# A change to a kernel

A Trainium2 kernel in raw Bass. Each change is traced through the code before it is run; then its result is given, and at the end why.

## The inputs

From the reference program:

~~~python
kernel_name = 'mk_decoder_preln_d1_seqx_r4_d7a771'
~~~

The reference program's inputs, by name, type and shape:

~~~text
x: float32 [8, 256, 256]
ctx_1024: float32 [8, 256, 256]
mask_Bx1x1xS2_ik0: int32 [8, 1, 1, 256]
L0_attn_Wq: float32 [256, 256]
L0_attn_bq: float32 [256]
L0_attn_Wk: float32 [256, 256]
L0_attn_bk: float32 [256]
L0_attn_Wv: float32 [256, 256]
L0_attn_bv: float32 [256]
L0_attn_Wo: float32 [256, 256]
L0_attn_bo: float32 [256]
L0_xattn_W_fc: float32 [256, 256]
L0_ffn_router_w: float32 [8, 256]
L0_ffn_router_b: float32 [8]
L0_ffn_lang_w: float32 [4, 256]
L0_ffn_lang_b: float32 [4]
L0_ffn_w1: float32 [8, 256, 1024]
L0_ffn_b1: float32 [8, 1024]
L0_ffn_w2: float32 [8, 1024, 256]
L0_ffn_b2: float32 [8, 256]
~~~

## The kernel

This version passes the check below. Parts that the changes do not touch are left out, as marked.

~~~python
# ... lines 1 to 5 stand in the diff
F32 = mybir.dt.float32
BF16 = mybir.dt.bfloat16
I32 = mybir.dt.int32
U32 = mybir.dt.uint32
ALU = mybir.AluOpType
ACT = mybir.ActivationFunctionType
AXX = mybir.AxisListType.X
P = 128
B, S, D = 8, 256, 256
H, HD = 16, 16
T = S // P
KC = D // P
NT = B * T
PARTS = 3
Q_PARTS = (0, 0, 0, 1, 1, 2)
K_PARTS = (0, 1, 2, 0, 1, 0)
STACK = 6 * HD
MASK0 = STACK
MAX0 = STACK + PARTS
# ... lines 25 to 37 stand in the diff
        part = (rest.view(np.uint32) & np.uint32(0xFFFF0000)).view(np.float32)
        out.append(float(part[0]))
        rest = rest - part
    return out
class Steps:
    def __init__(self, sem, per_pass, credit=0, by=1):
        self.sem, self.per_pass, self.credit, self.by, self.k = sem, per_pass, credit, by, 0
    def start(self):
        self.k = 0
    def end(self):
        if self.k != self.per_pass: print("COUNT", self.sem.name, self.k, self.per_pass)
    def done(self, instruction):
        self.k += 1
        instruction.then_inc(self.sem, self.by)
        return self.k
    def wait(self, engine, n, k=None):
        k = self.k if k is None else k
        engine.wait_ge(self.sem, (n * self.per_pass + k) * self.by + self.credit)
    def hold(self, engine, n, k=None, idle=None):
# ... lines 57 to 66 stand in the diff
            nc.vector.sem_inc(s.sem, 1)
    def start(self):
        self.unit = 0
        for s in self.full + self.free:
            s.start()
# ... lines 72 to 81 stand in the diff
    def take(self, engine, n, i):
# ... lines 83 to 88 stand in the diff
        dve.done(v.bn_stats(st["bn"][:, t, :], src[:, t, :]))
    dve.hold(v, n, idle=st["idle"])
    for t in range(T):
        dve.done(v.bn_aggr(st["mv"][:, t, :], st["bn"][:, t, :]))
    dve.wait(v, n)
    var, y, w = st["var"][:, :], st["rstd"][:, :], st["tmp"][:, :]
    dve.done(v.tensor_scalar(var, st["mv"][:, :, 1], EPS, None, ALU.add))
    dve.wait(v, n)
    dve.done(v.tensor_scalar(w.bitcast(I32), var.bitcast(I32), 1, None, ALU.logical_shift_right))
    dve.wait(v, n)
    dve.done(v.tensor_scalar(y.bitcast(I32), w.bitcast(I32), -1, float(RSQRT_MAGIC), ALU.mult, ALU.add))
    for _ in range(3):
        dve.wait(v, n)
        dve.done(v.tensor_tensor(w, y, y, ALU.mult))
        dve.wait(v, n)
        dve.done(v.scalar_tensor_tensor(out=w, in0=w, scalar=-0.5, in1=var, op0=ALU.mult, op1=ALU.mult))
        dve.wait(v, n)
        dve.done(v.scalar_tensor_tensor(out=y, in0=w, scalar=1.5, in1=y, op0=ALU.add, op1=ALU.mult))
    dve.wait(v, n)
    for t in range(T):
        k = dve.done(v.tensor_scalar(dst[:, t, :], src[:, t, :], st["mv"][:, t, 0:1], y[:, t:t + 1],
# ... lines 110 to 176 stand in the diff
        order = (Q_PARTS, K_PARTS)
        def block(w, b):
            return dst[w][:, :, b * HD:(b + 1) * HD]
# ... lines 180 to 347 stand in the diff
    cos, sin = [], []
    for at in (position // 16, position % 16):
        freq = at.astype(np.float32)[:, None] * inv
        cos += [np.cos(freq), np.cos(freq)]
        s = np.concatenate([np.sin(freq), np.sin(freq)], axis=1)
        s[:, 0::2] *= -1
        sin.append(s)
    return np.concatenate(cos + sin, axis=1).astype(np.float32)
def build(nc, x, ctx_in, mask, wq, bq, wk, bk, wv, bv, wo, bo, w_fc, router_w, router_b, lang_w, lang_b,
          w1, b1, w2, b2, rope, out):
    v, act, pe, pool, sp = nc.vector, nc.scalar, nc.tensor, nc.gpsimd, nc.sync
    rows = nc.dram_tensor("rows", [NT * P + P, D], F32, kind="Internal").ap()
    with ExitStack() as whole:
        def sb(name, shape, dt=F32, scope=whole):
            return scope.enter_context(nc.sbuf_tensor(name, shape, dt))
        def sem(name):
            return whole.enter_context(nc.semaphore(name))
        ident, identb = sb("ident", [P, P]), sb("identb", [P, P], BF16)
# ... lines 366 to 369 left out
        s_const, s_setup = Steps(sem("const"), 0), Steps(sem("setup"), 0)
        s_x0, s_x, s_ctx, s_small, s_w1, s_zero = (sem(f"load_{w}") for w in
                                                   ("x0", "x", "ctx", "small", "w1", "zero"))
        stored = Steps(sem("stored"), 2, by=16)
        attention = ExitStack()
        wqkv = sb("wqkv", [P, KC, 3 * D], scope=attention)
# ... lines 376 to 379 left out
        r_sb = sb("r_sb", [P, KC, E + L], scope=attention)
        r_bias = sb("r_bias", [P, E + L], scope=attention)
        bias_qkv = sb("bias_qkv", [P, 3 * D], scope=attention)
        bias_o = sb("bias_o", [P, D], scope=attention)
        table = sb("table", [P, T, 2, 8], scope=attention)
        cx = sb("cx", [P, T, D], scope=attention)
        mask_in = sb("mask_in", [NT, P], I32, scope=attention)
        mask_f = sb("mask_f", [NT, P], scope=attention)
        keep = sb("keep", [P, NT], scope=attention)
        keep_n = sb("keep_n", [P, T], scope=attention)
# ... lines 390 to 395 stand in the diff
        x_bias = sb("x_bias", [P, T, D], scope=attention)
        zeros = sb("zeros", [P, D], scope=attention)
        x_t = x.rearrange("b (t p) d -> p (b t) d", p=P)
        out_t = out[0:NT * P, :].rearrange("(t p) d -> p t d", p=P)
        rows_t = rows[0:NT * P, :].rearrange("(t p) d -> p t d", p=P)
        c_t = ctx_in.rearrange("b (t p) d -> p (b t) d", p=P)
        ctx_load = Steps(s_ctx, 1, by=16)
        sp.dma_start(xs[:, 0:T, :], x_t[:, 0:T, :]).then_inc(s_x0, 16)
        for i, w in enumerate((wq, wk, wv)):
            sp.dma_start(wqkv[:, :, i * D:(i + 1) * D], w.rearrange("(c p) n -> p c n", p=P)).then_inc(s_small, 16)
        small = 3
        for i, b_ in enumerate((bq, bk, bv)):
            sp.dma_start(bias_qkv[:, i * D:(i + 1) * D],
                         b_.rearrange("(a d) -> a d", a=1).broadcast_to([P, D])).then_inc(s_small, 16)
        sp.dma_start(table[:, :, :, :], rope.rearrange("(t p) (a d) -> p t a d", p=P, a=2)).then_inc(s_small, 16)
        sp.dma_start(bias_o[:, :], bo.rearrange("(a d) -> a d", a=1).broadcast_to([P, D])).then_inc(s_small, 16)
        sp.dma_start(r_bias[:, 0:E], router_b.rearrange("(a d) -> a d", a=1).broadcast_to([P, E])).then_inc(s_small, 16)
        sp.dma_start(r_bias[:, E:E + L], lang_b.rearrange("(a d) -> a d", a=1).broadcast_to([P, L])).then_inc(s_small, 16)
        sp.dma_start(wo_sb[:, :, :], wo.rearrange("(c p) n -> p c n", p=P)).then_inc(s_small, 16)
        sp.dma_start(fc_in[:, :, :], w_fc.rearrange("(c p) n -> p c n", p=P)).then_inc(s_small, 16)
        sp.dma_start(r_in[0:E, :], router_w).then_inc(s_small, 16)
        sp.dma_start(r_in[E:E + L, :], lang_w).then_inc(s_small, 16)
        sp.dma_start(mask_in[:, :], mask.rearrange("b a c (t p) -> (b a c t) p", p=P)).then_inc(s_small, 16)
        small += 3 + 9
        sp.dma_start(xs[:, T:NT, :], x_t[:, T:NT, :]).then_inc(s_x, 16)
        for e in range(E):
            sp.dma_start(w1_sb[0][:, e, :], w1[e, 0:P, :]).then_inc(s_w1, 16)
        s_const.done(pool.memset(ident[:, :], 0.0))
        s_const.done(pool.memset(upper[:, :], 1.0))
        s_const.wait(pool, 0)
        s_const.done(pool.affine_select(out=ident[:, :], in_=ident[:, :], compare_op=ALU.not_equal, fill=1.0,
                                        base=0, pattern=[[-1, P]], channel_multiplier=1))
        s_const.done(pool.affine_select(out=upper[:, :], in_=upper[:, :], compare_op=ALU.is_gt, fill=0.0,
                                        base=0, pattern=[[1, P]], channel_multiplier=-1))
        s_const.wait(pool, 0)
# ... lines 431 to 447 stand in the diff
            for k in range(KC):
                last = pe.transpose(bank[:, (c * KC + k) * P:(c * KC + k + 1) * P], fc_in[:, k, c * P:(c + 1) * P], ident[:, :])
        s_setup.done(last)
        s_setup.wait(v, 0)
        s_setup.done(v.tensor_copy(fc_sb[:, :, :].rearrange("p c n -> p (c n)"), bank))
        v.wait_ge(s_small, 16 * small)
# ... lines 454 to 463 left out
        s_setup.wait(v, 0)
        for a, part in enumerate(bf16_parts(NEG)):
            s_setup.done(v.tensor_scalar(neg[:, :, a], drop[:, :], part, None, ALU.mult))
        for engine in (v, act, pe, pool):
            s_setup.wait(engine, 0)
# ... lines 469 to 611 stand in the diff
        experts(nc, whole, sem, out, rows, logits, ident, upper, ones, w1_sb, s_w1, s_zero, w1, w2, b1, b2)
def route(nc, sb, sem, logits, upper, ones, bank):
    v, pe, pool, act = nc.vector, nc.tensor, nc.gpsimd, nc.scalar
    step = Steps(sem("route"), 0)
    def on(engine, instruction):
        step.done(instruction)
        step.wait(engine, 0)
    def tile(name, *shape, dt=F32):
        return sb(f"route_{name}", [P, *shape], dt)
    def last(ap, width):
# ... lines 622 to 630 left out
    index_i, index = tile("index_i", N_TILES, dt=I32), tile("index", N_TILES)
# ... lines 632 to 669 left out
    step.wait(pe, 0)
    chosen = work2[:, :, :].rearrange("p t e -> p (t e)")
    before, total = bank[:, 0:NT * E], bank[:, NT * E:2 * NT * E]
# ... lines 673 to 698 left out
    end = ends[1]
# ... lines 700 to 714 left out
    rest = work[:, :, :].rearrange("p t e -> p e t")
# ... lines 716 to 732 left out
def experts(nc, whole, sem, out, rows, logits, ident, upper, ones, w1_sb, s_w1, s_zero, w1, w2, b1, b2):
    v, act, pe, pool, sp = nc.vector, nc.scalar, nc.tensor, nc.gpsimd, nc.sync
    def sb(name, shape, dt=F32):
        return whole.enter_context(nc.sbuf_tensor(name, shape, dt))
    s_b, s_w1b, s_w2, s_b2 = (sem(f"load_{w}") for w in ("b1", "w1b", "w2", "b2"))
# ... lines 738 to 741 left out
    sp.wait_ge(s_zero, 16 * 2)
    sp.dma_start(b1_in[:, :], b1.rearrange("e (c p) -> (e c) p", p=P)).then_inc(s_b, 16)
    for e in range(E):
        sp.dma_start(w1_sb[1][:, e, :], w1[e, P:2 * P, :]).then_inc(s_w1b, 16)
    for e in range(E):
        sp.dma_start(w2_sb[:, e, :, :], w2[e].rearrange("(c p) d -> p c d", p=P)).then_inc(s_w2, 16)
    for e in range(E):
        sp.dma_start(b2_sb[:, e, :], b2[e:e + 1, :].broadcast_to([P, D])).then_inc(s_b2, 16)
    psum = whole.enter_context(nc.psum_tensor("experts_psum", [P, 7, BANK], F32))
# ... lines 751 to 755 left out
    step, place, facts, tile_expert, start, slot, lane = route(nc, sb, sem, logits, upper, ones, y_bank)
# ... lines 757 to 770 left out
    idle = sem("idle_tiles")
# ... lines 772 to 774 left out
    def after(engine, steps, j):
# ... lines 776 to 788 left out
    def fact(j):
# ... lines 790 to 792 left out
        for t in range(NT):
            last = pe.matmul(fact_bank[:, 0:3 + PARTS], hit[:, t, :],
# ... lines 795 to 818 left out
    def turn_x(j):
        after(pe, s_gather, j)
        after(pe, s_moved_x, j - 1)
        for c in range(KC):
            last = pe.transpose(x_bank[:, c * P:(c + 1) * P], x_rows[:, c * P:(c + 1) * P], ident[:, :])
# ... lines 824 to 831 left out
        for half in range(F // BANK):
# ... lines 833 to 879 left out
    for engine in (v, act, pe, pool):
# ... lines 881 to 885 left out
        for what, ahead in ((fact, 3), (turn_h, 0), (hits, 4), (up_layer, 1), (gather, 3), (turn_x, 2),
                            (down_layer, 0)):
# ... lines 888 to 918 left out
~~~

## The check

Each version is built for the chip and then run in the instruction-level simulator with its race detector on. The run must end, and the outputs must be finite and agree with the reference within bounds. A version can fail by a data race, a semaphore race, a deadlock, NaN or inf, wrong values, a read of memory that it has not written, or a refusal by the build. The simulator fills memory that was never written with NaN and refuses most reads of bytes that still belong to an earlier tile.

## Change 1, to the kernel above

~~~diff
--- before.py
+++ after.py
@@ -1,5 +1,4 @@
 from contextlib import ExitStack
-from itertools import chain
 import numpy as np
 import concourse.bass as bass
 from concourse import mybir
@@ -25,13 +24,16 @@
 ROWS = STACK + 2 * PARTS
 VW = 32
 BANK = 512
-MAX_PARTS = 5
+MAX_PARTS = 9
 NEG = -1e20
 EPS = 1e-5
 E, L, TOPK, F = 8, 4, 2, 1024
 FC = F // P
 N_TILES = (NT * P * TOPK - E) // P + E
 RSQRT_MAGIC = 0x5F3759DF
+COST = {"norm": 4.5, "turn": 1.3, "qk": 1.8, "rope": 3.0, "round": 0.8, "rest": 1.2, "again": 1.2, "stack": 0.7,
+        "max": 0.65, "max_parts": 1.0, "max_turn": 0.6, "max_dma": 3.5, "v": 0.9, "head": 1.1, "o_move": 0.9,
+        "normal": 1.1, "project": 2.0, "keys": 4.0, "lag_self": 7.0, "lag_cross": 14.0}
 def bf16_parts(value):
     rest, out = np.array([value], np.float32), []
     for _ in range(PARTS):
@@ -57,10 +59,10 @@
         self.wait(engine, n, k)
         engine.sem_inc(idle, 1)
 class Slots:
-    def __init__(self, full, free, banks, fills_per_pass):
-        per_pass = [(fills_per_pass + 1) // 2, fills_per_pass // 2]
-        self.full = [Steps(s, k) for s, k in zip(full, per_pass)]
-        self.free = [Steps(s, k, credit=1) for s, k in zip(free, per_pass)]
+    def __init__(self, sem, name, banks, fills_per_pass):
+        per_pass = [len(range(i, fills_per_pass, len(banks))) for i in range(len(banks))]
+        self.full = [Steps(sem(f"{name}_full{i}"), k) for i, k in enumerate(per_pass)]
+        self.free = [Steps(sem(f"{name}_free{i}"), k, credit=1) for i, k in enumerate(per_pass)]
         self.banks, self.unit = banks, 0
     def prime(self, nc):
         for s in self.free:
@@ -72,10 +74,10 @@
     def end(self):
         for s in self.full + self.free:
             s.end()
-    def fill(self, pe, n):
-        i = self.unit % 2
+    def fill(self, pe, n, after=()):
+        i = self.unit % len(self.banks)
         self.unit += 1
-        self.free[i].wait(pe, n)
+        wait_all(pe, n, [(self.free[i], self.free[i].k), *after])
         return i, self.banks[i]
     def filled(self, i, instruction):
         self.full[i].done(instruction)
@@ -83,6 +85,26 @@
         self.full[i].wait(engine, n)
     def taken(self, i, instruction):
         return self.free[i], self.free[i].done(instruction)
+class Stage:
+    def __init__(self, sem, name, banks, counts):
+        self.slots = Slots(sem, name, banks, counts["fills"])
+        self.dve, self.act, self.pool = (Steps(sem(f"{name}_{w}"), counts[w]) for w in ("dve", "act", "pool"))
+        self.all = [self.slots, self.dve, self.act, self.pool]
+    def start(self):
+        for s in self.all:
+            s.start()
+    def end(self):
+        for s in self.all:
+            s.end()
+def wait_all(engine, n, steps):
+    latest = {}
+    for counter, k in steps:
+        latest[counter] = max(k, latest.get(counter, 0))
+    for step in latest.items():
+        wait_for(engine, n, step)
+def wait_for(engine, n, step):
+    if not (isinstance(n, int) and n < 0):
+        step[0].wait(engine, n, step[1])
 def layer_norm(nc, n, dve, src, dst, st):
     v = nc.vector
     for t in range(T):
@@ -110,67 +132,62 @@
                                      ALU.subtract, ALU.mult))
     return k
 class Attention:
-    def __init__(self, nc, ctx, name, ident, identb, scale, steps):
+    def __init__(self, nc, ctx, name, ident, identb, scale, front, back):
         self.nc, self.name, self.scale, self.ident, self.identb = nc, name, scale, ident, identb
         def sb(what, shape, dt=F32):
             return ctx.enter_context(nc.sbuf_tensor(f"{name}_{what}", shape, dt))
         def sem(what):
             return ctx.enter_context(nc.semaphore(f"{name}_{what}"))
         self.psum = ctx.enter_context(nc.psum_tensor(f"{name}_psum", [P, 4, BANK], F32))
-        self.slots = Slots([sem("full0"), sem("full1")], [sem("free0"), sem("free1")],
-                           [self.psum[:, 0, :], self.psum[:, 1, :]], steps["fills"])
-        self.o_psum = self.psum[:, 2:4, :]
-        self.dve = Steps(sem("dve"), steps["dve"])
-        self.act = Steps(sem("act"), steps["act"])
-        self.pool = Steps(sem("pool"), steps["pool"])
+        self.front = Stage(sem, "front", [self.psum[:, 0, :]], front)
+        self.back = Stage(sem, "back", [self.psum[:, 1, :], self.psum[:, 2, :]], back)
+        self.o_psum = self.psum[:, 3, :]
         self.pv = Steps(sem("pv"), H)
-        self.max_dma = Steps(sem("max_dma"), PARTS, by=16)
-        self.all = [self.slots, self.dve, self.act, self.pool, self.pv, self.max_dma]
-        self.stats = {"bn": sb("bn", [P, T, 6]), "mv": sb("mv", [P, T, 2]), "var": sb("var", [P, T]),
-                      "rstd": sb("rstd", [P, T]), "tmp": sb("tmp", [P, T]), "idle": sem("idle_dve")}
-        self.idle_pool = sem("idle_pool")
+        self.max_dma = [Steps(sem(f"max_dma{i}"), PARTS, by=16) for i in range(2)]
+        self.back.all += [self.pv] + self.max_dma
+        self.idle = {w: sem(f"idle_{w}") for w in ("dve", "pool")}
+        def stats(w):
+            return {"bn": sb(f"bn{w}", [P, T, 6]), "mv": sb(f"mv{w}", [P, T, 2]), "var": sb(f"var{w}", [P, T]),
+                    "rstd": sb(f"rstd{w}", [P, T]), "tmp": sb(f"tmp{w}", [P, T]), "idle": self.idle["dve"]}
+        self.stats, self.stats_out = stats(0), stats(1)
         self.xn = sb("xn", [P, T, D])
-        self.xnT = sb("xnT", [P, KC, T, P])
         self.rest = sb("rest", [P, 2, T, D])
         self.parts = [sb(f"parts_{w}", [P, T, H, ROWS], BF16) for w in "qk"]
         self.stack = [sb(f"stack_{w}", [ROWS, H, T, P], BF16) for w in "qk"]
         self.v = sb("v", [P, T, H, VW])
         self.neg_max = sb("neg_max", [P, T, H])
         self.max_rest = sb("max_rest", [P, T, H])
-        self.max_parts = sb("max_parts", [P, T, MAX_PARTS, H], BF16)
-        self.maxT = sb("maxT", [PARTS * H, T, P], BF16)
+        self.max_parts = sb("max_parts", [P, 2, T, MAX_PARTS, H // 2], BF16)
+        self.maxT = sb("maxT", [PARTS * H // 2, 2, T, P], BF16)
         self.p = sb("p", [P, 2, BANK])
-        self.oT = self.rest[:, :, :, :].rearrange("p w t d -> p (w t) d")
+        self.oT = sb("oT", [P, 4, S])
         self.rden = sb("rden", [P, T, H])
-        self.ctx, self.ctxT = self.xn, self.xnT
+        self.ctx = sb("ctx", [P, T, D])
+        self.ctxT = sb("ctxT", [P, KC, T, P])
+        self.split_done = self.stacked = self.v_done = self.out_done = None
     def setup(self, count):
         nc = self.nc
         q, k = self.parts
-        count.done(nc.gpsimd.memset(self.max_parts[:, :, :, :], 0.0))
+        count.done(nc.gpsimd.memset(self.max_parts[:, :, :, :, :], 0.0))
         for what, value in ((q[:, :, :, MASK0:MAX0], 1.0), (q[:, :, :, MAX0:ROWS], 0.0),
                             (k[:, :, :, MASK0:MAX0], 0.0), (k[:, :, :, MAX0:ROWS], 1.0),
                             (self.v[:, :, :, HD:HD + 1], 1.0), (self.v[:, :, :, HD + 1:VW], 0.0)):
             count.done(nc.gpsimd.memset(what, value))
-    def start(self):
-        for s in self.all:
-            s.start()
-    def end(self):
-        for s in self.all:
-            s.end()
-    def turn_rows(self, n, rows, turned, ready):
+    def turn_rows(self, n, stage, rows, turned, before=()):
         nc = self.nc
-        ready(nc.tensor)
-        i, bank = self.slots.fill(nc.tensor, n)
+        i, bank = stage.slots.fill(nc.tensor, n)
         for c in range(KC):
             for t in range(T):
                 last = nc.tensor.transpose(bank[:, (c * T + t) * P:(c * T + t + 1) * P],
                                            rows[:, t, c * P:(c + 1) * P], self.ident)
-        self.slots.filled(i, last)
-        self.slots.take(nc.scalar, n, i)
-        copy = nc.scalar.copy(turned.rearrange("p c t q -> p (c t q)"), bank)
-        return self.slots.taken(i, copy)
+        stage.slots.filled(i, last)
+        for m, step in before:
+            wait_for(nc.scalar, m, step)
+        stage.slots.take(nc.scalar, n, i)
+        copy = nc.scalar.copy(turned[:, :, :, :].rearrange("p c t q -> p (c t q)"), bank)
+        return stage.slots.taken(i, copy)
     def split(self, n, q, k):
-        nc, dve, act = self.nc, self.dve, self.act
+        nc, dve, act = self.nc, self.front.dve, self.front.act
         src = [q.rearrange("p t (h d) -> p (t h) d", d=HD), k.rearrange("p t (h d) -> p (t h) d", d=HD)]
         rest = [self.rest[:, w].rearrange("p t (h d) -> p (t h) d", d=HD) for w in range(2)]
         dst = [x.rearrange("p t h r -> p (t h) r") for x in self.parts]
@@ -180,168 +197,185 @@
         def again(w, part):
             at = [b for b in range(6) if order[w][b] == part]
             blocks = dst[w][:, :, 0:STACK].rearrange("p g (b d) -> p g b d", d=HD)
-            dve.done(nc.vector.tensor_copy(
+            return dve.done(nc.vector.tensor_copy(
                 blocks[:, :, at[1]:at[-1] + 1:at[-1] - at[-2], :],
                 blocks[:, :, at[0]:at[0] + 1, :].broadcast_to([P, T * H, len(at) - 1, HD])))
         def rounded(w, part, src):
             return act.done(nc.scalar.copy(block(w, order[w].index(part)), src))
+        for engine in (nc.scalar, nc.vector):
+            wait_all(engine, n - 1, self.stacked or ())
         k_part = [rounded(w, 0, src[w]) for w in range(2)]
-        yield 0.8
+        yield COST["round"]
         for w in range(2):
             act.wait(nc.vector, n, k_part[w])
             k_rest = dve.done(nc.vector.tensor_tensor(rest[w], src[w], block(w, order[w].index(0)), ALU.subtract))
             dve.wait(nc.scalar, n, k_rest)
             k_part[w] = rounded(w, 1, rest[w])
-        yield 1.2
+        yield COST["rest"]
         for w in range(2):
             again(w, 0)
-        yield 1.5
+        yield COST["again"]
         for w in range(2):
             act.wait(nc.vector, n, k_part[w])
             dve.done(nc.vector.tensor_tensor(block(w, order[w].index(2)), rest[w],
                                              block(w, order[w].index(1)), ALU.subtract))
-        yield 1.2
+        yield COST["rest"]
         for w in range(2):
-            again(w, 1)
-        self.split_done = dve.k
-        yield 1.0
-    def stacks(self, n):
-        nc = self.nc
-        self.dve.wait(nc.tensor, n, self.split_done)
-        for g in range(4):
+            k_last = again(w, 1)
+        self.split_done = (dve, k_last)
+        yield COST["again"]
+    def stack_and_max(self, n, half):
+        nc, v, pe = self.nc, self.nc.vector, self.nc.tensor
+        slots, dve = self.back.slots, self.back.dve
+        qs, ks = self.stack
+        stacked = {}
+        wait_for(pe, n, self.split_done)
+        for g in (2 * half, 2 * half + 1):
             for w in range(2):
-                i, bank = self.slots.fill(nc.tensor, n)
+                i, bank = slots.fill(pe, n)
                 turned = bank.bitcast(BF16)
                 for j in range(4):
                     for t in range(T):
-                        last = nc.tensor.transpose(turned[0:ROWS, (j * T + t) * P:(j * T + t + 1) * P],
-                                                   self.parts[w][:, t, 4 * g + j, :], self.identb)
-                self.slots.filled(i, last)
-                engine = nc.scalar if w else nc.vector
-                self.slots.take(engine, n, i)
-                copy = nc.scalar.copy if w else nc.vector.tensor_copy
+                        last = pe.transpose(turned[0:ROWS, (j * T + t) * P:(j * T + t + 1) * P],
+                                            self.parts[w][:, t, 4 * g + j, :], self.identb)
+                slots.filled(i, last)
+                engine = nc.scalar if w else v
+                slots.take(engine, n, i)
+                copy = nc.scalar.copy if w else v.tensor_copy
                 out = self.stack[w][:, 4 * g:4 * g + 4].rearrange("r h t p -> r (h t p)")
-                self.slots.taken(i, copy(out, turned[0:ROWS, :]))
-                yield 0.7
-    def maxima(self, n):
-        nc, dve, v, pe = self.nc, self.dve, self.nc.vector, self.nc.tensor
-        qs, ks = self.stack
-        for s in self.slots.free:
-            s.wait(pe, n)
-        for h in range(H):
-            i, bank = self.slots.fill(pe, n)
+                stacked[g, w] = slots.taken(i, copy(out, turned[0:ROWS, :]))
+                yield COST["stack"]
+        self.stacked = [stacked[g, 0], stacked[g, 1]]
+        heads, maxima = range(half * H // 2, (half + 1) * H // 2), []
+        for h in heads:
+            i, bank = slots.fill(pe, n, [stacked[h // 4, w] for w in range(2)] if h % 4 == 0 else ())
             for t in range(T):
                 last = pe.matmul(bank[:, t * S:(t + 1) * S], qs[0:MAX0, h, t, :],
                                  ks[0:MAX0, h].rearrange("r t p -> r (t p)"), start=True, stop=True)
-            self.slots.filled(i, last)
-            self.slots.take(v, n, i)
-            _, k = self.slots.taken(i, v.tensor_reduce(self.neg_max[:, :, h:h + 1],
-                                                       bank.rearrange("p (t k) -> p t k", t=T),
-                                                       AXX, ALU.max, negate=True))
-            yield 0.65
-        for s in self.slots.free:
-            s.wait(v, n)
-        mp = self.max_parts
-        dve.done(v.tensor_copy(mp[:, :, 0, :], self.neg_max[:, :, :]))
+            slots.filled(i, last)
+            slots.take(v, n, i)
+            maxed = slots.taken(i, v.tensor_reduce(self.neg_max[:, :, h:h + 1],
+                                                   bank.rearrange("p (t k) -> p t k", t=T),
+                                                   AXX, ALU.max, negate=True))
+            maxima.append(maxed)
+            yield COST["max"]
+        mp = self.max_parts[:, half]
+        neg_max, rest = (x[:, :, heads[0]:heads[-1] + 1] for x in (self.neg_max, self.max_rest))
+        wait_all(v, n, maxima)
+        dve.done(v.tensor_copy(mp[:, :, 0, :], neg_max))
         dve.wait(v, n)
-        dve.done(v.tensor_tensor(self.max_rest[:, :, :], self.neg_max[:, :, :], mp[:, :, 0, :], ALU.subtract))
+        dve.done(v.tensor_tensor(rest, neg_max, mp[:, :, 0, :], ALU.subtract))
         dve.wait(v, n)
-        dve.done(v.tensor_copy(mp[:, :, 1, :], self.max_rest[:, :, :]))
+        dve.done(v.tensor_copy(mp[:, :, 1, :], rest))
         dve.wait(v, n)
-        k = dve.done(v.tensor_tensor(mp[:, :, 2, :], self.max_rest[:, :, :], mp[:, :, 1, :], ALU.subtract))
-        yield 1.2
+        k = dve.done(v.tensor_tensor(mp[:, :, 2, :], rest, mp[:, :, 1, :], ALU.subtract))
+        yield COST["max_parts"]
         dve.wait(pe, n, k)
-        i, bank = self.slots.fill(pe, n)
+        i, bank = slots.fill(pe, n)
         turned = bank.bitcast(BF16)
         for t in range(T):
-            last = pe.transpose(turned[0:MAX_PARTS * H, t * P:(t + 1) * P],
+            last = pe.transpose(turned[0:MAX_PARTS * H // 2, t * P:(t + 1) * P],
                                 mp[:, t].rearrange("p a h -> p (a h)"), self.identb)
-        self.slots.filled(i, last)
-        self.slots.take(v, n, i)
-        free, k = self.slots.taken(i, v.tensor_copy(self.maxT[:, :, :].rearrange("r t p -> r (t p)"),
-                                                    turned[0:PARTS * H, 0:S]))
-        free.wait(nc.sync, n, k)
+        slots.filled(i, last)
+        slots.take(v, n, i)
+        written = slots.taken(i, v.tensor_copy(self.maxT[:, half].rearrange("r t p -> r (t p)"),
+                                               turned[0:PARTS * H // 2, 0:S]))
+        wait_for(nc.sync, n, written)
         for a in range(PARTS):
-            self.max_dma.done(nc.sync.dma_start(qs[MAX0 + a:MAX0 + a + 1],
-                                                self.maxT[a * H:(a + 1) * H, :, :]))
-        yield 4.0
-    def softmax_values(self, n, v_ready):
+            self.max_dma[half].done(nc.sync.dma_start(qs[MAX0 + a:MAX0 + a + 1, heads[0]:heads[-1] + 1],
+                                                      self.maxT[a * H // 2:(a + 1) * H // 2, half]))
+        yield COST["max_turn"]
+    def softmax_values(self, n, half, lag=0.0):
         nc, pe, act = self.nc, self.nc.tensor, self.nc.scalar
+        slots = self.back.slots
         qs, ks = self.stack
         exp_done = {}
+        heads = range(half * H // 2, (half + 1) * H // 2)
+        yield lag
         def scores(h):
-            i, bank = self.slots.fill(pe, n)
+            i, bank = slots.fill(pe, n)
             for t in range(T):
                 last = pe.matmul(bank[:, t * S:(t + 1) * S], ks[:, h, t, :],
                                  qs[:, h].rearrange("r t p -> r (t p)"), start=True, stop=True)
-            self.slots.filled(i, last)
-            self.slots.take(act, n, i)
+            slots.filled(i, last)
+            slots.take(act, n, i)
             if h >= 2:
                 self.pv.wait(act, n, h - 1)
-            exp_done[h] = self.slots.taken(i, act.activation(self.p[:, h % 2, :], bank, ACT.Exp,
-                                                             scale=self.scale))
+            exp_done[h] = slots.taken(i, act.activation(self.p[:, h % 2, :], bank, ACT.Exp, scale=self.scale))
         def values(h):
-            free, k = exp_done[h]
-            free.wait(pe, n, k)
+            wait_for(pe, n, exp_done[h])
+            if half and h == heads[0]:
+                wait_for(pe, n, self.o_moved)
+            if h == heads[0]:
+                wait_all(pe, n, self.v_done)
             g, j = h // 4, h % 4
-            out = self.o_psum[32 * j:32 * j + 32, g // 2, (g % 2) * S:(g % 2 + 1) * S]
+            out = self.o_psum[32 * j:32 * j + 32, (g % 2) * S:(g % 2 + 1) * S]
             for t in range(T):
                 last = pe.matmul(out, self.v[:, t, h, :], self.p[:, h % 2, t * S:(t + 1) * S],
                                  start=(t == 0), stop=(t == T - 1))
             self.pv.done(last)
-        self.max_dma.wait(pe, n)
-        v_ready(pe)
-        for h in range(H + 1):
-            if h < H:
+        self.max_dma[half].wait(pe, n, PARTS)
+        for h in list(heads) + [heads[-1] + 1]:
+            if h in heads:
                 scores(h)
-            if h >= 1:
+            if h > heads[0]:
                 values(h - 1)
-            yield 1.1
+            yield COST["head"]
+        self.pv.wait(nc.vector, n, heads[-1] + 1)
+        k = self.back.dve.done(nc.vector.tensor_copy(
+            self.oT[:, 2 * half:2 * half + 2, :].rearrange("p g s -> p (g s)"), self.o_psum))
+        self.o_moved = (self.back.dve, k)
+        yield COST["o_move"] if half else 0.0
     def outputs(self, n, weight):
-        nc, pe, v, act, dve = self.nc, self.nc.tensor, self.nc.vector, self.nc.scalar, self.dve
-        flat = self.oT[:, :, :].rearrange("p g s -> p (g s)")
-        self.pv.wait(v, n)
-        k_dve = dve.done(v.tensor_copy(flat[:, 0:BANK], self.o_psum[:, 0, :]))
-        self.pv.wait(act, n)
-        k_act = self.act.done(act.copy(flat[:, BANK:2 * BANK], self.o_psum[:, 1, :]))
-        dve.wait(pe, n, k_dve)
-        yield 1.2
-        self.act.wait(pe, n, k_act)
+        nc, pe, v = self.nc, self.nc.tensor, self.nc.vector
+        slots, dve = self.back.slots, self.back.dve
+        wait_for(pe, n, self.o_moved)
         for t in range(T):
-            i, bank = self.slots.fill(pe, n)
+            i, bank = slots.fill(pe, n)
             for g in range(4):
                 last = pe.transpose(bank[:, g * P:(g + 1) * P], self.oT[:, g, t * P:(t + 1) * P], self.ident)
-            self.slots.filled(i, last)
-            self.slots.take(v, n, i)
+            slots.filled(i, last)
+            slots.take(v, n, i)
             heads = bank.rearrange("p (h w) -> p h w", w=VW)
             rden = self.rden[:, t, :].rearrange("p (h a) -> p h a", a=1)
             dve.done(v.reciprocal(rden, heads[:, :, HD:HD + 1]))
             dve.wait(v, n)
-            ready, k = self.slots.taken(i, v.tensor_tensor(
+            written = slots.taken(i, v.tensor_tensor(
                 self.ctx[:, t, :].rearrange("p (h d) -> p h d", d=HD), heads[:, :, 0:HD],
                 rden.broadcast_to([P, H, HD]), ALU.mult))
-            yield 1.2
-        def ctx_ready(engine):
-            for s in self.slots.free:
-                s.wait(engine, n)
-        turned, k = self.turn_rows(n, self.ctx, self.ctxT[:, :, :, :], ctx_ready)
-        yield 1.3
-        turned.wait(pe, n, k)
-        self.out_slot = self.project(n, self.ctxT, weight, D)
-    def project(self, n, rowsT, weight, width):
+            wait_for(pe, n, written)
+            yield COST["normal"]
+        turned = self.turn_rows(n, self.back, self.ctx, self.ctxT)
+        yield COST["turn"]
+        wait_for(pe, n, turned)
+        self.out_slot = self.project(n, self.back, self.ctxT, weight, D)
+    def project(self, n, stage, rowsT, weight, width):
         pe = self.nc.tensor
-        i, bank = self.slots.fill(pe, n)
+        i, bank = stage.slots.fill(pe, n)
         for t in range(T):
             for c in range(KC):
                 last = pe.matmul(bank[:, t * width:(t + 1) * width], rowsT[:, c, t, :], weight[:, c, :],
                                  start=(c == 0), stop=(c == KC - 1))
-        self.slots.filled(i, last)
+        stage.slots.filled(i, last)
         return i, bank
-def interleave(*passes):
-    at = [0.0] * len(passes)
-    while min(at) < float("inf"):
-        i = at.index(min(at))
-        at[i] += next(passes[i], float("inf"))
+def together(*passes):
+    at, ended, now = [0.0] * len(passes), 0.0, 0.0
+    running = list(range(len(passes)))
+    while running:
+        i = min(running, key=lambda i: at[i])
+        cost = next(passes[i], None)
+        if cost is None:
+            running.remove(i)
+            ended = max(ended, at[i])
+        else:
+            at[i] += cost
+        if running and min(at[i] for i in running) > now:
+            yield min(at[i] for i in running) - now
+            now = min(at[i] for i in running)
+    yield max(ended - now, 0.0)
+def queue(*passes):
+    for _ in together(*passes):
+        pass
 def rope_tables():
     position = np.arange(S)
     inv = np.float32(1.0) / np.float32(10000.0) ** (np.arange(2, dtype=np.float32) / np.float32(2.0))
@@ -390,6 +424,7 @@
         drop = sb("drop", [P, NT], scope=attention)
         neg = sb("neg", [P, NT, PARTS], BF16, scope=attention)
         qk = sb("qk", [P, 2, T, D], scope=attention)
+        xnT = sb("xnT", [P, KC, T, P], scope=attention)
         turn_a = sb("turn_a", [P, 2, T, H, 8], scope=attention)
         turn_b = sb("turn_b", [P, 2, T, H, 8], scope=attention)
         ctx_keep = sb("ctx_keep", [P, T, D], scope=attention)
@@ -431,17 +466,18 @@
         s_const.done(pool.tensor_copy(identb[:, :], ident[:, :]))
         s_const.done(pool.memset(ones[:, :], 1.0))
         s_const.done(pool.memset(zeros[:, :], 0.0))
-        steps_self = {"fills": 50, "dve": 40, "act": 5, "pool": 1}
-        steps_cross = {"fills": 47, "dve": 51, "act": 5, "pool": 7}
-        a1 = Attention(nc, attention, "self", ident[:, :], identb[:, :], HD ** -0.5, steps_self)
-        a2 = Attention(nc, attention, "cross", ident[:, :], identb[:, :], 1.0 / D ** 0.5, steps_cross)
+        a1 = Attention(nc, attention, "self", ident[:, :], identb[:, :], HD ** -0.5,
+                       {"fills": 3, "dve": 33, "act": 4, "pool": 0}, {"fills": 48, "dve": 12, "act": 0, "pool": 1})
+        a2 = Attention(nc, attention, "cross", ident[:, :], identb[:, :], 1.0 / D ** 0.5,
+                       {"fills": 0, "dve": 26, "act": 4, "pool": 5}, {"fills": 48, "dve": 30, "act": 0, "pool": 2})
         for a in (a1, a2):
-            a.slots.prime(nc)
+            a.front.slots.prime(nc)
+            a.back.slots.prime(nc)
             a.setup(s_const)
         s_const.wait(act, 0)
         act.dma_start(rows[NT * P:NT * P + P, :], zeros[:, :]).then_inc(s_zero, 16)
         act.dma_start(out[NT * P:NT * P + P, :], zeros[:, :]).then_inc(s_zero, 16)
-        bank = a2.psum[:, 3, :]
+        bank = a2.o_psum
         s_const.wait(pe, 0)
         pe.wait_ge(s_small, 16 * small)
         for c in range(KC):
@@ -469,143 +505,156 @@
             s_const.wait(engine, 0)
         def residual(n):
             return xs[:, bass.ds(n * T, T), :]
-        def self_first(n):
-            a = a1
-            a.start()
-            k = layer_norm(nc, n, a.dve, residual(n), a.xn[:, :, :], a.stats)
-            yield 4.5
-            turned, k_t = a.turn_rows(n, a.xn, a.xnT[:, :, :, :], lambda engine: a.dve.wait(engine, n, k))
-            yield 1.3
-            turned.wait(pe, n, k_t)
+        def self_front(n):
+            a, f = a1, a1.front
+            f.start()
+            yield COST["lag_self"]
+            k = layer_norm(nc, n, f.dve, residual(n), a.xn[:, :, :], a.stats)
+            yield COST["norm"]
+            f.dve.wait(pe, n, k)
+            a.turned = a.turn_rows(n, f, a.xn, xnT, [(n - 1, step) for step in a.v_done or ()])
+            yield COST["turn"]
+            wait_for(pe, n, a.turned)
             for t in range(T):
-                for lo, width in ((0, 2 * D), (2 * D, D)):
-                    i, bank = a.slots.fill(pe, n)
-                    for c in range(KC):
-                        last = pe.matmul(bank[:, 0:width], a.xnT[:, c, t, :], wqkv[:, c, lo:lo + width],
-                                         start=(c == 0), stop=(c == KC - 1))
-                    a.slots.filled(i, last)
-                    a.slots.take(v, n, i)
-                    if lo == 0:
-                        o = qk[:, :, t, :]
-                        i0 = bank.rearrange("p (w d) -> p w d", w=2)
-                        i1 = bias_qkv[:, 0:width].rearrange("p (w d) -> p w d", w=2)
-                    else:
-                        o = a.v[:, t, :, 0:HD]
-                        i0 = bank[:, 0:D].rearrange("p (h d) -> p h d", d=HD)
-                        i1 = bias_qkv[:, lo:lo + D].rearrange("p (h d) -> p h d", d=HD)
-                    a.slots.taken(i, v.tensor_tensor(o, i0, i1, ALU.add))
-                    yield 1.7 if lo == 0 else 0.9
-            for s in a.slots.free:
-                s.wait(v, n)
-            v_step = [(s, s.k) for s in a.slots.free]
+                i, bank = f.slots.fill(pe, n)
+                for c in range(KC):
+                    last = pe.matmul(bank, xnT[:, c, t, :], wqkv[:, c, 0:2 * D], start=(c == 0), stop=(c == KC - 1))
+                f.slots.filled(i, last)
+                f.slots.take(v, n, i)
+                step = f.slots.taken(i, v.tensor_tensor(
+                    qk[:, :, t, :], bank.rearrange("p (w d) -> p w d", w=2),
+                    bias_qkv[:, 0:2 * D].rearrange("p (w d) -> p w d", w=2), ALU.add))
+                yield COST["qk"]
+            wait_for(v, n, step)
             part = qk[:, :, :, :].rearrange("p w t (h d) -> p w t h d", d=HD)[:, :, :, :, 4:12]
             for t in range(T):
                 cos = table[:, t, 0, :].rearrange("p (a b d) -> p a b d", a=1, b=1).broadcast_to([P, 2, H, 8])
-                a.dve.done(v.tensor_tensor(turn_a[:, :, t], part[:, :, t], cos, ALU.mult))
+                f.dve.done(v.tensor_tensor(turn_a[:, :, t], part[:, :, t], cos, ALU.mult))
                 for z in range(2):
                     sin = table[:, t, 1, :].rearrange("p (a b d) -> p a b d", a=1, b=1)[:, :, :, z::2]
-                    a.dve.done(v.tensor_tensor(turn_b[:, :, t, :, z::2], part[:, :, t, :, 1 - z::2],
+                    f.dve.done(v.tensor_tensor(turn_b[:, :, t, :, z::2], part[:, :, t, :, 1 - z::2],
                                                sin.broadcast_to([P, 2, H, 4]), ALU.mult))
-            a.dve.wait(v, n)
-            k_rope = a.dve.done(v.tensor_tensor(part.rearrange("p w t h d -> p (w t h) d"),
+            f.dve.wait(v, n)
+            k_rope = f.dve.done(v.tensor_tensor(part.rearrange("p w t h d -> p (w t h) d"),
                                                 turn_a[:, :, :, :, :].rearrange("p w t h d -> p (w t h) d"),
                                                 turn_b[:, :, :, :, :].rearrange("p w t h d -> p (w t h) d"), ALU.add))
-            a.dve.wait(act, n, k_rope)
-            a.dve.wait(v, n, k_rope)
-            a.dve.wait(pool, n, k_rope)
-            a.pool.done(pool.tensor_tensor(x_bias[:, :, :], residual(n), bias_o[:, :]
-                                                    .rearrange("p (a d) -> p a d", a=1).broadcast_to([P, T, D]), ALU.add))
-            yield 3.0
+            yield COST["rope"]
+            f.dve.wait(act, n, k_rope)
+            f.dve.wait(v, n, k_rope)
             yield from a.split(n, qk[:, 0], qk[:, 1])
-            yield from a.stacks(n)
-            yield from a.maxima(n)
-            a.v_step = v_step
-        def self_second(n):
-            a = a1
-            yield from a.softmax_values(n, lambda engine: [s.wait(engine, n, k) for s, k in a.v_step])
+            f.end()
+        def self_back(n):
+            a, f = a1, a1.back
+            f.start()
+            a.v_done = []
+            wait_for(pe, n, a.turned)
+            for t in range(T):
+                i, bank = f.slots.fill(pe, n)
+                for c in range(KC):
+                    last = pe.matmul(bank[:, 0:D], xnT[:, c, t, :], wqkv[:, c, 2 * D:3 * D],
+                                     start=(c == 0), stop=(c == KC - 1))
+                f.slots.filled(i, last)
+                f.slots.take(v, n, i)
+                a.v_done.append(f.slots.taken(i, v.tensor_tensor(
+                    a.v[:, t, :, 0:HD], bank[:, 0:D].rearrange("p (h d) -> p h d", d=HD),
+                    bias_qkv[:, 2 * D:3 * D].rearrange("p (h d) -> p h d", d=HD), ALU.add)))
+                yield COST["v"]
+            wait_for(pool, n, a.v_done[0])
+            f.pool.done(pool.tensor_tensor(x_bias[:, :, :], residual(n), bias_o[:, :]
+                                           .rearrange("p (a d) -> p a d", a=1).broadcast_to([P, T, D]), ALU.add))
+            yield from a.stack_and_max(n, 0)
+            yield from together(a.stack_and_max(n, 1), a.softmax_values(n, 0, COST["max_dma"]))
+            yield from a.softmax_values(n, 1)
             yield from a.outputs(n, wo_sb)
             i, bank = a.out_slot
-            a.pool.wait(v, n, a.pool.per_pass)
-            a.slots.take(v, n, i)
-            a.slots.taken(i, v.tensor_tensor(residual(n), bank.rearrange("p (t d) -> p t d", t=T),
-                                             x_bias[:, :, :], ALU.add))
-            yield 2.0
-            a.end()
-        def cross_first(n):
-            a = a2
-            a.start()
-            for s in a1.slots.free:
-                s.wait(v, n, s.per_pass)
-            k_norm = layer_norm(nc, n, a.dve, residual(n), a.xn[:, :, :], a.stats)
-            a.dve.wait(sp, n, k_norm)
+            f.pool.wait(v, n)
+            f.slots.take(v, n, i)
+            a.out_done = f.slots.taken(i, v.tensor_tensor(residual(n), bank.rearrange("p (t d) -> p t d", t=T),
+                                                          x_bias[:, :, :], ALU.add))
+            yield COST["project"]
+            f.end()
+        def cross_front(n):
+            a, f = a2, a2.front
+            f.start()
+            yield COST["lag_cross"]
+            wait_for(v, n, a1.out_done)
+            k_norm = layer_norm(nc, n, f.dve, residual(n), a.xn[:, :, :], a.stats)
+            wait_all(sp, n - 1, a.v_done or ())
+            f.dve.wait(sp, n, k_norm)
             ctx_load.start()
             ctx_load.done(sp.dma_start(cx[:, :, :], c_t[:, bass.ds(n * T, T), :]))
-            a.dve.wait(pool, n, k_norm)
-            a.pool.done(pool.tensor_copy(keep_n[:, :], keep[:, bass.ds(n * T, T)]))
-            a.pool.wait(pool, n)
-            ctx_load.hold(pool, n, idle=a.idle_pool)
+            f.dve.wait(pool, n, k_norm)
+            wait_all(pool, n - 1, a.stacked or ())
+            f.pool.done(pool.tensor_copy(keep_n[:, :], keep[:, bass.ds(n * T, T)]))
             for t in range(T):
-                a.pool.done(pool.tensor_scalar(ctx_keep[:, t, :], cx[:, t, :],
-                                               keep_n[:, t:t + 1], None, ALU.mult))
-            k_keys = a.pool.k
+                f.pool.done(pool.tensor_copy(a.parts[1][:, t, :, MASK0:MAX0],
+                                             neg[:, bass.ds(n * T + t, 1), :].broadcast_to([P, H, PARTS])))
+            f.pool.wait(pool, n)
+            ctx_load.hold(pool, n, idle=a.idle["pool"])
             for t in range(T):
-                a.pool.done(pool.tensor_copy(a.v[:, t, :, 0:HD], cx[:, t, :].rearrange("p (h d) -> p h d", d=HD)))
-                a.pool.done(pool.tensor_copy(a.parts[1][:, t, :, MASK0:MAX0],
-                                             neg[:, bass.ds(n * T + t, 1), :].broadcast_to([P, H, PARTS])))
-            k_values = a.pool.k
-            yield 4.5
-            a.dve.wait(act, n, k_norm)
-            a.dve.wait(v, n, k_norm)
-            a.pool.wait(act, n, k_keys)
-            a.pool.wait(v, n, k_keys)
+                f.pool.done(pool.tensor_scalar(ctx_keep[:, t, :], cx[:, t, :], keep_n[:, t:t + 1], None, ALU.mult))
+            yield COST["keys"]
+            for engine in (act, v):
+                f.dve.wait(engine, n, k_norm)
+                f.pool.wait(engine, n)
             yield from a.split(n, a.xn[:, :, :], ctx_keep[:, :, :])
-            a.pool.wait(pe, n, k_values)
-            yield from a.stacks(n)
-            a.k_values = k_values
-            yield from a.maxima(n)
-        def cross_second(n):
-            a = a2
-            yield from a.softmax_values(n, lambda engine: a.pool.wait(engine, n, a.k_values))
+            f.end()
+        def cross_back(n):
+            a, f = a2, a2.back
+            f.start()
+            wait_for(pool, n, a.split_done)
+            if not (isinstance(n, int) and n == 0):
+                wait_for(pool, n - 1, a.out_done)
+            pool.sem_inc(a.idle["pool"], 1)
+            for t in range(T):
+                f.pool.done(pool.tensor_copy(a.v[:, t, :, 0:HD], cx[:, t, :].rearrange("p (h d) -> p h d", d=HD)))
+            a.v_done = [(f.pool, f.pool.k)]
+            yield from a.stack_and_max(n, 0)
+            yield from together(a.stack_and_max(n, 1), a.softmax_values(n, 0, COST["max_dma"]))
+            yield from a.softmax_values(n, 1)
             yield from a.outputs(n, fc_sb)
             i, bank = a.out_slot
-            a.slots.take(v, n, i)
-            free, k = a.slots.taken(i, v.tensor_tensor(residual(n), bank.rearrange("p (t d) -> p t d", t=T),
-                                                       residual(n), ALU.add))
-            free.wait(v, n, k)
-            yield 2.0
-            k = layer_norm(nc, n, a.dve, residual(n), a.xn[:, :, :], a.stats)
-            a.dve.wait(sp, n, k)
+            f.slots.take(v, n, i)
+            summed = f.slots.taken(i, v.tensor_tensor(residual(n), bank.rearrange("p (t d) -> p t d", t=T),
+                                                      residual(n), ALU.add))
+            wait_for(v, n, summed)
+            a.out_done = summed
+            yield COST["project"]
+            k = layer_norm(nc, n, f.dve, residual(n), a.ctx[:, :, :], a.stats_out)
+            f.dve.wait(sp, n, k)
             stored.start()
             stored.done(sp.dma_start(out_t[:, bass.ds(n * T, T), :], residual(n)))
-            stored.done(sp.dma_start(rows_t[:, bass.ds(n * T, T), :], a.xn[:, :, :]))
-            yield 4.5
-            turned, k_t = a.turn_rows(n, a.xn, a.xnT[:, :, :, :], lambda engine: a.dve.wait(engine, n, k))
-            yield 1.3
-            turned.wait(pe, n, k_t)
-            i, bank = a.project(n, a.xnT, r_sb, E + L)
+            stored.done(sp.dma_start(rows_t[:, bass.ds(n * T, T), :], a.ctx[:, :, :]))
+            yield COST["norm"]
+            f.dve.wait(pe, n, k)
+            turned = a.turn_rows(n, f, a.ctx, a.ctxT)
+            yield COST["turn"]
+            wait_for(pe, n, turned)
+            i, bank = a.project(n, f, a.ctxT, r_sb, E + L)
             stored.wait(v, n)
-            a.slots.take(v, n, i)
-            a.slots.taken(i, v.tensor_tensor(
+            f.slots.take(v, n, i)
+            a.pass_done = f.slots.taken(i, v.tensor_tensor(
                 logits[:, bass.ds(n * T, T), :], bank[:, 0:T * (E + L)].rearrange("p (t e) -> p t e", t=T),
                 r_bias[:, :].rearrange("p (a e) -> p a e", a=1).broadcast_to([P, T, E + L]), ALU.add))
-            yield 2.0
-            a.end()
+            yield COST["project"]
+            f.end()
+        def turn(m):
+            stages = ((self_back, 0), (cross_back, -2), (self_front, 1), (cross_front, -1))
+            queue(*(stage(m + ahead) for stage, ahead in stages
+                    if not isinstance(m, int) or 0 <= m + ahead < B))
         v.wait_ge(s_x0, 16)
-        interleave(self_first(0))
-        interleave(self_second(0))
+        turn(-1)
         v.wait_ge(s_x, 16)
         pool.wait_ge(s_x, 16)
-        interleave(self_first(1))
-        interleave(self_second(1), cross_first(0))
-        with nc.Fori(2, B) as n:
-            interleave(chain(self_first(n), self_second(n)), chain(cross_second(n - 2), cross_first(n - 1)))
-        interleave(cross_second(B - 2))
-        interleave(cross_first(B - 1))
-        interleave(cross_second(B - 1))
+        turn(0)
+        turn(1)
+        turn(2)
+        with nc.Fori(3, B - 1) as m:
+            turn(m)
+        for m in range(B - 1, B + 2):
+            turn(m)
         for engine in (v, act, pe, pool, sp):
-            for s in a2.slots.free:
-                s.wait(engine, B - 1, s.per_pass)
-            a2.pool.wait(engine, B - 1, a2.pool.per_pass)
+            wait_for(engine, B - 1, a2.pass_done)
         attention.close()
         stored.wait(sp, B - 1, 2)
         stored.wait(pool, B - 1, 2)
~~~

### Trace

1. The hunks in order.
- Constants: `MAX_PARTS` 5→9, and a `COST` table that orders emission.
- `Slots` takes any number of banks; `fill` gains `after`. New `Stage`, `wait_all`, `wait_for`.
- `Attention`: PSUM bank 0 is front, banks 1 and 2 are back, bank 3 is `o_psum`. `max_dma` becomes two semaphores. `max_parts`, `maxT` split by half; `oT`, `ctx`, `ctxT` get own storage; `xnT` becomes one shared buffer.
- `split`, `stack_and_max`, `softmax_values`, `outputs`, `project` work by halves and stages.
- `interleave` becomes `together`/`queue`.
- `build`: four stages per `turn(m)`, with `Fori(3, B - 1)`.

2. Do the counts match `per_pass`?
- Self front fills: 1 turn + 2 qk = 3.
- Self back: 2 v + 8 stacks + 16 maxima + 2 max turns + 16 scores + 2 outputs + 1 turn + 1 project = 48.
- Cross back: the v fills go, and a second turn and the router project come: 48. Two banks give 24 each.
- `layer_norm` is 2+2+3+9+2 = 18 DVE steps. Self front is 18 + 7 rope + 8 split = 33; cross front is 18+8 = 26.
- Back DVE is 8 max parts + 2 o copies + 2 reciprocals = 12, and 30 with the second norm.
- Act is 4 in each front. Pool is 0/1 for self and 1+2+2 = 5, then 2, for cross.
All agree with the dictionaries, so waits in later passes do not drift.

3. Do the stages cover every pass? `turn(-1)` runs only `self_front(0)`; `turn(0)` adds `self_back(0)`; `turn(1)` adds `cross_front(0)`; `turn(2)` adds `cross_back(0)`. The loop has m = 3..6, so self_back 3..6, cross_back 1..4, self_front 4..7, cross_front 2..5. Then m = 7 runs self_back 7, cross_back 5, cross_front 6; m = 8 runs cross_back 6, cross_front 7; m = 9 runs cross_back 7. Each index 0..7 occurs once per stage.

4. Can a front pass overwrite `parts` while the back pass still transposes them? `split` has `wait_all(engine, n - 1, self.stacked or ())`, and `stacked` is set per half, so the record must be that of half 1 when it is emitted.
- self_back: v ends at 1.8, half 0 at 1.8+2.8+5.2+1.0+0.6 = 11.4, half 1 stacks at 14.2, where `stacked` is set. self_front: lag 7, norm to 11.5, turn to 12.8, qk to 16.4, rope to 19.4, then split. 19.4 > 14.2.
- cross_back: half 0 ends at 9.6, `stacked` is set at 12.4. cross_front resumes at 14.0, where pool's mask writes read the record.
The record is (3,0) on one slot and (3,1) on the other; 15 self fills precede half 1's stacks, so g=3 takes slots 1 and 0. Earlier copies on each slot are ordered before those counts. Closed.

5. `xnT` has one writer (act, front) and PE readers in front and back. Back's v matmul waits `a.turned`. For pass n+1 act waits `[(n - 1, step) for step in a.v_done or ()]`, in that caller's own n. `v_done` is emitted by 1.8 and used at 11.5. The add that raises it follows the v matmul, so the old data is consumed. The qk matmuls of the earlier pass precede the new transposes on PE; the Trainium skill's TensorE page says matmuls start and complete in program order. Closed.

6. Is one `o_psum` bank enough? Half 0 writes g = 0,1 at columns 0 and 256; half 1 writes g = 2,3 at the same columns. DVE copies after `self.pv.wait(nc.vector, n, heads[-1] + 1)`, at 8 and 16. Half 1's first values wait `self.o_moved`; that name is already half 0's, because half 1 follows the whole `together`. The next pass's half 0 has no such wait, but `outputs` made PE wait for half 1's `o_moved` earlier on the same queue. Within a bank, each head's two-matmul group closes before the next opens, so `start` clears no open sum, as the PSUM page requires. DVE reads while PE is kept off that bank. Closed.

7. Heads and maxima under interleaving. Half 1 stacks write heads 8..15 while half 0 scores read 0..7: disjoint bytes. Maxima wait on `stacked[h // 4, w]` at h = 0, 4, 8, 12. `maxT` is [24, 2, T, P]; `a * H // 2` gives rows 0, 8, 16, and each DMA moves 8 heads. The transpose gives 72 rows, of which 24 are read; all 72 source columns were written by `setup`'s memset. Three DMAs add 48 to one `max_dma[half]`, and PE waits for all 48, which is what the DMA page needs (only the full count means landed). Exp waits `pv` at h − 1 before reusing `p[h % 2]`; scores(8) needs 7, and values(7) was already emitted with half 0. `p` of the previous pass is read by PE before the new scores.

8. The cross v and `cx`. Pool waits `split_done` of n and `out_done` of n − 1 before writing `a.v`; PE waits the pool count before values. SP waits `v_done` of n − 1 before reloading `cx`; cross_back emits it at time 0, cross_front at 14. `ctx_keep` reads of n − 1 end before `stacked` of n − 1, which pool waits for. `keep_n` is waited before use. Mask bytes reach PE through `f.pool.wait(engine, n)` on act and DVE, then `split_done`.

9. `a.ctx` holds the attention result, then the final norm. DVE rewrites it after taking the output project, which follows the transposes. The row store reads it, and `stored.wait(v, n)` holds DVE before the logits, so the next pass cannot overwrite it first. `ctxT` is written twice by act; the second copy follows PE transposes queued after the first project. `stats_out` keeps back from front's statistics.

10. Is there a cycle? Every fill, filled, take and taken is emitted before a later fill of that slot; `out_slot` is taken without a yield in between. Other waits name counts emitted earlier in the turn or in previous turns: cross_front waits `a1.out_done` from the previous turn, with the same k. Negative passes are skipped by `wait_for`. Emission order is therefore a valid order for all queues, SP's included. Closed.

11. `x_bias` on pool reads `residual(n)`; pool has waited `s_x`, not `s_x0`, but `v_done[0]` comes from DVE after `v.wait_ge(s_x0, 16)`. DVE's final add waits the pool step.

12. Space and legality. PSUM stays at 4+4 banks; the setup bank `a2.o_psum` is still bank 3. SBUF grows by roughly 6.5 KiB per attention plus 2 KiB; some allocations are left out, so the total cannot be formed. Pool touches only SBUF. The five-dimensional memset of `max_parts` is contiguous, with four free dimensions. At the end all engines wait `a2.pass_done`, the last DVE step, before the buffers close.

13. Weighing: no fault found. The riskiest access is the front's rewriting of `parts`, whose wait depends on emission time; `wait_all(engine, n - 1, self.stacked or ())` closes it with margins of 5.2 (self split) and 1.6 (cross). What remains is unseen space and builder rules. The forecast is a pass.

Verdict before the run: it passes the check (chance of passing: 82 in 100).

### Result

The version passed the check.

## Why change 1 passed

A near version deadlocked:

~~~text
DeadlockException: Deadlock detected!
simulate(): machine quiescent with 7 timeline(s) still parked — deadlock:
  Core 0: DVE waits for an instruction of its own.
  The program has branches, so an instruction said to be still to come may never run.
  Core 0: DVE is stuck at I-2745 (TensorTensor, kernel.py:265): cross_back_dve (Sem135) is 31 and must be >= 32. DVE I-2739 (TensorCopy, kernel.py:263) adds 1 on each pass of its loop, and DVE is stuck in that loop at I-2745; 119 more instructions would add to it.
[cut]
~~~

From that version to this one (the hunks that bear on the fault; 8 others are left out):

~~~diff
--- before.py
+++ after.py
@@ -468,5 +470,5 @@
                        {"fills": 3, "dve": 33, "act": 4, "pool": 0}, {"fills": 48, "dve": 12, "act": 0, "pool": 1})
         a2 = Attention(nc, attention, "cross", ident[:, :], identb[:, :], 1.0 / D ** 0.5,
-                       {"fills": 0, "dve": 26, "act": 4, "pool": 5}, {"fills": 48, "dve": 31, "act": 0, "pool": 2})
+                       {"fills": 0, "dve": 26, "act": 4, "pool": 5}, {"fills": 48, "dve": 30, "act": 0, "pool": 2})
         for a in (a1, a2):
             a.front.slots.prime(nc)
~~~

The place that could most easily break is the per-pass constant. `Steps.wait` computes `(n * self.per_pass + k) * self.by + self.credit`, so a constant that differs from the increments emitted in one pass goes wrong from pass 1 on. For the cross back stage the code emits 8 max-part steps (4 per half), 2 `oT` copies, 2 reciprocals and 18 `layer_norm` steps, which makes 30. This version declares `"dve": 30`.

The near version declared `"dve": 31`. Its pass 0 was unharmed, because n = 0 removes the constant. In pass 1, reached on the first trip of `Fori(3, B - 1)`, the first `dve.done(v.tensor_copy(mp[:, :, 0, :], neg_max))` raises the semaphore to 30 + 1 = 31. The following `dve.wait(v, n)` asks for 31 + 1 = 32. The message says exactly this: `cross_back_dve` is 31 and must be at least 32, DVE is parked at a TensorTensor, and the TensorCopy before it adds 1. DVE waits for an increment that only its own later instructions would give.

The rule comes from the code: `per_pass` must equal the `done` calls of one pass. The message confirms it.

On a chip. No chip run of this version is shown, and a pass in the simulator leaves that open.

The trace in hindsight. The forecast was right. Step 2 decided it: 12 back steps plus 18 of the second norm give 30, and its "waits in later passes do not drift" is the fact the near version lacked. Step 10's claim that emission order suits all queues holds only with those counts.

Step 12 is false in "roughly 6.5 KiB per attention": `oT` 4096, `ctx` 2048, `max_parts` 256, `maxT` 512 and `stats_out` 88 bytes, with `ctxT` replacing the old `xnT`, give 7000 bytes, about 6.8 KiB. That step also rested on left-out allocations; the result settles that the build found space and accepted the operands. No second fault was named.

To carry over. When a change moves work between stages whose waits are computed as `n * per_pass + k`, recount every `done` of one pass against the declared constant, since a count too high by one passes at n = 0 and hangs at n = 1 where the extra increment can only come from work behind the wait.
